# A change to a kernel

A Trainium2 kernel in raw Bass. Each change is traced through the code before it is run; then its result is given, and at the end why.

## The inputs

From the reference program:

~~~python
kernel_name = 'mk_macaron_d1_jaxref_r8_3c3bdf'
~~~

The reference program's inputs, by name, type and shape:

~~~text
L0_attn_x: float32 [1, 1024, 256]
L0_attn_Wq: float32 [256, 256]
L0_attn_bq: float32 [256]
L0_attn_Wk: float32 [256, 64]
L0_attn_bk: float32 [64]
L0_attn_Wv: float32 [256, 64]
L0_attn_bv: float32 [64]
L0_attn_Wo: float32 [256, 256]
L0_attn_bo: float32 [256]
L0_ffn_gate_w: float32 [16, 256]
L0_ffn_sgate_w: float32 [1, 256]
L0_ffn_w13: float32 [16, 352, 256]
L0_ffn_w2: float32 [16, 256, 176]
L0_ffn_shared_gate_up_w: float32 [1408, 256]
L0_ffn_shared_down_w: float32 [256, 704]
~~~

## The kernel

This version passes the check below. Parts that the changes do not touch are left out, as marked.

~~~python
import concourse.bass as bass
from concourse import mybir
from contextlib import ExitStack
F32, F16, BF16, I32 = mybir.dt.float32, mybir.dt.float16, mybir.dt.bfloat16, mybir.dt.int32
ALU, ACT, AX = mybir.AluOpType, mybir.ActivationFunctionType, mybir.AxisListType
P = 128
T, D = 1024, 256
TT = T // P
KC = D // P
NE, FE, FS = 16, 176, 704
TOPK = 4
FEXP = NE * FE
MX = FEXP // P
MT = -(-(FEXP + FS) // P)
FR = FEXP + FS - (MT - 1) * P
assert 2 * FR == P
NS = MT - MX
NX = T * 4 // P + NE - 1
FB = FE - P
WGU = 2 * KC * FE
WE_N = 2 * WGU + 4 * D
OFF_A, OFF_B = 2 * WGU, 2 * WGU + 2 * D
NST = 4
CAP = T + P
XR = D + NE + 2
NG_E = 4
WC = 3 * D
NG = NE + 1
# ... lines 29 to 34 stand in the diff
QKV = QW + 2 * KW
ROW = 32
GLO = P // ROW
GHI = NKV // GLO
EPS = 1e-5
WS = 64.0
NEG = -1.0e30
SCALE = HD ** -0.5
RING = 3
# ... lines 44 to 49 stand in the diff
    streams = [[], [], [], []]
    for t in range(-2, TT + 1):
        streams[1] += [("sp", t)] * (0 <= t < TT) + [("pj", t + 2)] * (t + 2 < TT) + [("kx", t - 1)] * (t >= 1)
    k, late = 0, []
    for i, t in enumerate(ORDER):
        streams[0].append(("q1", i))
        for h in range(NH):
# ... lines 57 to 69 left out
    for i, t in enumerate(ORDER):
        for g in range(GHI):
            for kt in range(t + 1):
                streams[3] += [("st", n, pair, 2 * i + g, g, kt, i) for pair in range(2)]
                if last:
                    streams[3].append(("pv",) + last)
                    if last[3] == ORDER[last[4]]:
# ... lines 77 to 82 left out
    def work(e):
        kind, t = e[0], e[1]
        if kind == "va":
            return [(DVE, 3.2)], []
        if kind == "pj":
            return [(PE, 1.0), (DVE, 1.2), (POOL, 1.8)], [("sp", t - 2)]
        if kind == "sp":
            return [(ACTE, 0.9), (DVE, 0.7)], [("pj", t)]
        if kind == "kx":
            return [(PE, 0.15), (ACTE, 1.1)], [("sp", t)]
        if kind == "q1":
            return [(PE, 0.5), (ACTE, 1.0)], [("kx", ORDER[t])]
        if kind == "m":
            cols = min(4, ORDER[e[2]] + 1 - 4 * e[4]) * P
# ... lines 97 to 101 left out
        if kind == "st":
            diag = e[5] == ORDER[e[6]]
# ... lines 104 to 115 left out
    free, done, ring, events, at = [0.0] * 4, {}, [0.0] * RING, [], [0] * 4
    def start(e):
        ops, after = work(e)
        begin = free[ops[0][0]]
        for a in after:
            if a[1] < 0:
                continue
            if a not in done:
                return None
            begin = max(begin, done[a])
# ... lines 126 to 128 left out
    while any(at[i] < len(streams[i]) for i in range(4)):
        ready = [(b, i) for i in range(4) if at[i] < len(streams[i])
                 for b in [start(streams[i][at[i]])] if b is not None]
        begin, i = min(ready)
        e = streams[i][at[i]]
        at[i] += 1
# ... lines 135 to 139 left out
        done[e if e[0] != "st" else e[:3]] = now
        if e[0] == "pv" and e[4] == ORDER[e[5]]:
            done[("last_pv", e[2])] = now
        if e[0] == "st" and e[2] == 1 and e[5] == ORDER[e[6]]:
            done[("last_st", e[3])] = now
# ... lines 145 to 148 left out
def staging_jobs():
    jobs = [("S", s) for s in range(NS)]
    for g, pairs in enumerate(((0, 2, 4), (6, 8, 10), (12, 14, 16), (18, 20))):
        jobs += [("P", m) for m in pairs] + [("A", g), ("B", g)]
    return jobs + [("Q", k) for k in range(KC)]
def expert_spans(m):
    f, out = m * P, []
    while f < (m + 1) * P:
        e, i = divmod(f, FE)
        n = min(FE - i, (m + 1) * P - f)
# ... lines 159 to 161 left out
def build(nc, x_in, w_in, gate_in, qkvo_in, bias_in, rope_in, ident_in, mask_in, out):
    ctx = ExitStack()
    with ctx:
        def sb(name, shape, dt):
            return ctx.enter_context(nc.sbuf_tensor(name, shape, dt))
        def sem(name):
            return ctx.enter_context(nc.semaphore(name))
# ... lines 169 to 171 left out
        acc_dram = [[nc.dram_tensor(f"acc_dram{f}{a}", (T + P, D), F32).ap() for a in range(2)] for f in range(2)]
        x_res = sb("x_res", [P, TT, D], F32)
        xT = sb("xT", [P, 2, KC, T], F16)
        W_sh = sb("W_sh", [P, 2, NS, WC], F16)
        W_ex = sb("W_ex", [P, NE, WE_N], F16)
# ... lines 177 to 211 left out
        qaug = R2[:, :].bitcast(F16).rearrange("p (t h r) -> p t h r", t=TT, r=ROW)
        acc = R2[:, :].rearrange("p (a t d) -> p a t d", a=2, t=TT)
        prob = R1[:, 0:4096].rearrange("p (s g n) -> p s g n", s=2, g=GLO)
        kT = sb("kT", [P, NKV, T], F16)
        stage = kT[:, :, :].rearrange("p g n -> p (g n)").bitcast(F32).rearrange("p (s n) -> p s n", s=NST)
# ... lines 217 to 228 left out
        zeros = rot_b[:, 0, 0:D]
# ... lines 230 to 240 left out
        o_hl = sb("o_hl", [P, 2, D], F16)
        oTT = sb("oTT", [P, 2, KC, P], F16)
        st = sb("st", [P, TT, 6], F32)
        mv = sb("mv", [P, TT, 2], F32)
        sd = sb("sd", [P, TT], F32)
        rs = sb("rs", [P, TT], F32)
# ... lines 247 to 252 stand in the diff
        top = sb("top", [P, TT, 8], F32)
        rest = sb("rest", [P, TT, NE + TOPK], F32)
        coef = sb("coef", [P, 4], F32)
        coef_of = sb("coef_of", [P, NE], F32)
        ones = sb("ones", [P, P], F16)
        below = sb("below", [P, P], F16)
# ... lines 259 to 264 left out
        s_w = [sem(f"s_w{i}") for i in range(NST)]
# ... lines 266 to 272 left out
        s_var = sem("s_var")
        s_sd = sem("s_sd")
# ... lines 275 to 289 left out
        s_zero = [sem(f"s_zero{f}") for f in range(2)]
# ... lines 291 to 305 left out
        s_sge = sem("s_sge")
        s_he = sem("s_he")
        s_hhie = sem("s_hhie")
        s_hloe = sem("s_hloe")
        s_hp = sem("s_hp")
        s_hTe = sem("s_hTe")
# ... lines 312 to 318 stand in the diff
        s_ready = sem("s_ready")
        s_xb = sem("s_xb")
        s_vals = sem("s_vals")
        s_swap = sem("s_swap")
        s_rot = sem("s_rot")
        s_qkhi = sem("s_qkhi")
# ... lines 325 to 327 left out
        s_m = sem("s_m")
# ... lines 329 to 336 left out
        jobs = staging_jobs()
# ... lines 338 to 343 left out
        def filled(eng, e):
            eng.wait_ge(s_fill[turn[e] % RING], turn[e] // RING + 1)
            return ring_bank[turn[e] % RING]
        def taken(eng, e):
            eng.wait_ge(s_free[turn[e] % RING], turn[e] // RING + 1)
        def free_of(e):
            return s_free[turn[e] % RING]
# ... lines 351 to 357 stand in the diff
            if kind == "S":
                return [(W_sh[:, part, i, :], src[:, 0:WC])]
            if kind == "Q":
                return [(qkvo_h[:, part, i, :], src[:, 0:QKV + D])]
            if kind == "P":
                out = []
                for half in range(2):
                    tile = src[:, half * 2 * D:(half + 1) * 2 * D].rearrange("p (u k n) -> p k u n", u=2, k=KC)
                    for e, f, c, n in expert_spans(i + half):
# ... lines 367 to 375 stand in the diff
            return range(first, first + counts[2 * s + c])
        job_of_tile = {1: 21, 3: 22, 5: 23, 7: 24, 13: 25, 15: 26}
        group_jobs = [max(j for j, job in enumerate(jobs) if job == ("B", g)) + 1 for g in range(NE // NG_E)]
        block = ctx.enter_context(nc.Block())
        w_rows = w_in.rearrange("m p n -> (m p) n")[:, 2 * D:3 * D]
        def load_job(eng, j):
            kind, i = jobs[j]
            to, done = stage[:, j % NST, :], s_w[j % NST]
            if kind == "S":
                eng.dma_start(to[:, 0:WC], w_in[MX + i]).then_inc(done, 16)
            elif kind == "Q":
                eng.dma_start(to[:, 0:QKV + D], qkvo_in[:, i, :]).then_inc(done, 16)
            elif kind == "P":
                eng.dma_start(to.rearrange("p (m n) -> p m n", m=2),
                              w_in[i:i + 2, :, 0:2 * D].rearrange("m p n -> p m n")).then_inc(done, 16)
            else:
                rows = w_rows[NG_E * i * FE:NG_E * (i + 1) * FE, :].rearrange("(e f) n -> f e n", e=NG_E)
                to = to.rearrange("p (e n) -> p e n", e=NG_E)
                if kind == "A":
# ... lines 395 to 401 stand in the diff
                n = f * NX + s
                if s == 0:
                    sp.wait_ge(s_tab, f + 1)
                    sp.wait_ge(s_pad, 16 * (NE * (f + 1) + 1))
                    sp.wait_ge(s_scat, 16 * NK * (f + 1))
                if n >= 8:
                    sp.wait_ge(s_xgp, n - 7)
                    sp.wait_ge(s_add[n % 2], adds_up_to(n - 8))
                r = sp.value_load(tab_r[0:1, s:s + 1], min_val=0, max_val=NE * CAP)
                sp.dma_start(row_f[:, n % 8, :], xg_dram[bass.ds(r, P), :]).then_inc(s_xg[n % 8], 16)
            def fill_pads(f):
                sp.wait_ge(s_pad_src, f + 1)
                if f == 0:
                    sp.dma_start(xg_dram[NE * CAP:NE * CAP + P, :], pad_f).then_inc(s_pad, 16)
                sp.wait_ge(s_tab_p, f + 1)
# ... lines 417 to 432 stand in the diff
                if t == TPC - 1:
                    sp.dma_start(ident[:], ident_in).then_inc(s_const, 16)
                    sp.dma_start(gate_f[:], gate_in).then_inc(s_const, 16)
                if t >= TT - 2:
                    load_job(sp, t - TT + 2)
            for j in range(2, NST):
                load_job(sp, j)
            sp.dma_start(maskf, mask_in).then_inc(s_late, 16)
# ... lines 441 to 462 stand in the diff
                nc.gpsimd.iota(e_row[:], pattern=[[CAP, NE]], base=1, channel_multiplier=0,
                               allow_small_or_imprecise_dtypes=True)
                nc.gpsimd.iota(step128[:], pattern=[[P, TT]], base=0, channel_multiplier=0,
                               allow_small_or_imprecise_dtypes=True)
                nc.gpsimd.iota(index[:], pattern=[[1, NX + 1]], base=0, channel_multiplier=0,
                               allow_small_or_imprecise_dtypes=True)
                nc.gpsimd.memset(ones[:], 1.0)
                nc.gpsimd.memset(zeros, 0.0).then_inc(s_pool, 1)
# ... lines 471 to 473 left out
            def attention_tiles(s):
                if s == 18:
                    pool.wait_ge(s_wlo, len(jobs))
                    nc.gpsimd.memset(kT[:, 0:NKV // 2, :].rearrange("p g n -> p (g n)").bitcast(F32), 0.0)
                elif s == 24:
                    nc.gpsimd.memset(kT[:, NKV // 2:NKV, :].rearrange("p g n -> p (g n)").bitcast(F32), 0.0)
# ... lines 480 to 485 stand in the diff
                    nc.gpsimd.memset(vals[:, :, :, HD:HD + 1], 1.0).then_inc(s_ready, 1)
            def pad_rows():
                nc.gpsimd.memset(pad_f[:, 0:D + NE], 0.0)
                nc.gpsimd.iota(pad_f[:, D + NE:XR].bitcast(I32), pattern=[[0, XR - D - NE]], base=T,
                               channel_multiplier=1).then_inc(s_pad_src, 1)
            def token_numbers():
                nc.gpsimd.iota(token, pattern=[[P, TT], [0, XR - D - NE]], base=0,
# ... lines 493 to 498 stand in the diff
            def scatter(f):
                pool.wait_ge(s_token, f + 1)
                pool.wait_ge(s_slot, f + 1)
                pool.wait_ge(s_xl[0], (2 * f + 1) * TPC)
                pool.wait_ge(s_xl[1], (2 * f + 1) * TPC)
                for t in range(TT):
                    for k in range(TOPK):
                        nc.gpsimd.indirect_dma_start(
                            xg_dram, bass.IndirectOffsetOnAxis(ap=slot[:, t, k:k + 1], axis=0),
                            row_f[:, t, :], None).then_inc(s_scat, 16)
            def add_up(f, s):
# ... lines 510 to 516 stand in the diff
                    acc_dram[f][n % 2], bass.IndirectOffsetOnAxis(ap=row_i[:, n % 8, D + NE:D + NE + 1], axis=0),
                    y_sb[:, n % 4, :], None, compute_op=ALU.add).then_inc(s_add[n % 2], 16)
            constants()
            token_numbers()
            pad_rows()
            low_parts(0)
            scatter(0)
# ... lines 524 to 531 stand in the diff
                if t >= 2:
                    pool.wait_ge(s_qklo, t - 1)
                cos = rope[:, 0, t, :].unsqueeze(1).to_broadcast([P, NH + NKV, HD])
                ra = rot_a[:, t % 2, :]
                nc.gpsimd.tensor_tensor(ra.rearrange("p (h d) -> p h d", d=HD),
                                        qkv[:, t % 2, 0:QW + KW].rearrange("p (h d) -> p h d", d=HD),
                                        cos, ALU.mult).then_inc(s_pool, 1)
                pool.wait_ge(s_pool, 3 + t)
                pool.wait_ge(s_swap, t + 1)
                nc.gpsimd.tensor_tensor(ra, ra, rot_b[:, t % 2], ALU.add).then_inc(s_rot, 1)
            pool.wait_ge(s_xn, 2 * TT)
            for t in range(TT):
                nc.gpsimd.tensor_tensor(x_res[:, t, :], x_res[:, t, :], bias[:, QKV:QKV + D],
                                        ALU.add).then_inc(s_xb, 1)
# ... lines 546 to 552 left out
        def _(act):
            def weights_high(j):
                act.wait_ge(s_w[j % NST], 16 * loads_up_to(j))
                parts = job_parts(j, 0)
                for to, src in parts:
                    ins = nc.scalar.activation(to, src, ACT.Copy, scale=WS)
                ins.then_inc(s_whi, 1)
                if j >= 1 and j + NST - 1 < len(jobs):
# ... lines 561 to 570 stand in the diff
                def evacuate(t):
# ... lines 572 to 590 stand in the diff
                if n >= 1:
                    act.wait_ge(s_v[c], n)
                nc.scalar.activation(sg[0:rows, c, :], bank[c][0:rows, :], ACT.Silu,
                                     scale=1.0 / WS).then_inc(s_sg[c], 1)
            def high(f, s, c):
                n, rows = f * NS + s, FR if s == NS - 1 else P
                act.wait_ge(s_v[c], n + 1)
                if n >= 2:
                    act.wait_ge(s_y[c], n - 1)
                nc.scalar.activation(hT[0:rows, 0, s % 2, c * CH:(c + 1) * CH], v[0:rows, s % 2, c, :],
# ... lines 601 to 607 left out
            def silu_expert(n):
                act.wait_ge(s_gue, n + 1)
                if n >= 2:
                    act.wait_ge(s_he, n - 1)
                nc.scalar.activation(sg_e[:, n % 2, :], gu_bank[n % 2][:, 0:FE], ACT.Silu,
                                     scale=1.0 / WS).then_inc(s_sge, 1)
            def high_expert(n):
                act.wait_ge(s_he, n + 1)
                if n >= 2:
                    act.wait_ge(s_hp, n - 1)
# ... lines 618 to 623 stand in the diff
                        silu(f, s, c)
                        if f == 0:
                            for j in jobs_of_position(s, c):
                                weights_high(j)
                        high(f, s, c)
                for s in range(-1, NX + 2):
                    n = f * NX + s
# ... lines 631 to 641 left out
            for e in events:
                kind, t = e[0], e[1]
                if kind == "sp":
                    act.wait_ge(s_rot, t + 1)
                    if t == 0:
                        act.wait_ge(s_ready, 2)
                    q = rot_a[:, t % 2, 0:QW].rearrange("p (h d) -> p h d", d=HD).unsqueeze(2)
                    k = rot_a[:, t % 2, QW:QW + KW].rearrange("p (h d) -> p h d", d=HD).unsqueeze(2)
                    nc.scalar.activation(qaug[:, t].rearrange("p h (a d) -> p h a d", d=HD)[:, :, 0:4:2, :],
                                         q.to_broadcast([P, NH, 2, HD]), ACT.Copy)
                    nc.scalar.activation(kaug[:, t].rearrange("p h (a d) -> p h a d", d=HD)[:, :, 0:2, :],
                                         k.to_broadcast([P, NKV, 2, HD]), ACT.Copy).then_inc(s_qkhi, 1)
                elif kind == "kx":
                    ps = filled(act, e)[:, 0:P].bitcast(F16).rearrange("p (a n) -> p a n", a=GHI)
                    for g in range(GLO):
                        rows = slice(ROW * g, ROW * (g + 1))
                        ins = nc.scalar.activation(kT[rows, g:NKV:GLO, t * P:(t + 1) * P], ps[rows], ACT.Copy)
                    ins.then_inc(free_of(e), 1)
                elif kind == "q1":
# ... lines 661 to 663 left out
                elif kind == "q2":
# ... lines 665 to 667 left out
                elif kind == "st":
                    n, pair = e[1], e[2]
                    act.wait_ge(s_st, 2 * n + pair + 1)
                    if n >= 2:
                        act.wait_ge(s_pv, n - 1)
                    nc.scalar.activation(prob[:, n % 2, 2 * pair:2 * pair + 2, :].rearrange("p g n -> p (g n)"),
                                         psum[:, 1024 * pair:1024 * (pair + 1)], ACT.Exp,
                                         scale=SCALE).then_inc(s_exp, 1)
                elif kind == "o":
# ... lines 677 to 681 left out
                elif kind == "f2a":
# ... lines 683 to 685 left out
                elif kind == "f2b":
# ... lines 687 to 689 left out
            layer_norm(2)
            ffn(1)
        @block.vector
        def _(dve):
            chain = [0]
            def link(ins):
                chain[0] += 1
# ... lines 697 to 709 stand in the diff
                    link(ins)
# ... lines 711 to 739 stand in the diff
                    if t > TPC:
                        low_part(t - 1)
                low_part(TT - 1)
            def router(f):
                dve.wait_ge(s_lg, f + 1)
                link(nc.vector.tensor_scalar(lg[:], bank[6][:, 0:TT * NG].rearrange("p (t e) -> p t e", t=TT),
                                             1.0 / WS, None, ALU.mult))
                link(nc.vector.tensor_reduce(mx[:], lg[:, :, 0:NE], axis=AX.X, op=ALU.max))
                nc.vector.tensor_tensor(lg[:, :, 0:NE], lg[:, :, 0:NE],
                                        mx[:, :].unsqueeze(2).to_broadcast([P, TT, NE]), ALU.subtract)
# ... lines 750 to 752 left out
                nc.vector.tensor_reduce(den[:, :, 0:1], ex[:, :, 0:NE], axis=AX.X, op=ALU.add)
                link(nc.vector.tensor_scalar(den[:, :, 1:2], ex[:, :, NE:NG], 1.0, None, ALU.add))
                link(nc.vector.reciprocal(rden[:], den[:]))
                link(nc.vector.tensor_tensor(pr[:, :, 0:NE], ex[:, :, 0:NE],
                                             rden[:, :, 0:1].to_broadcast([P, TT, NE]), ALU.mult))
                for t in range(TT):
                    ins = nc.vector.max(top[:, t, :], pr[:, t, :])
                link(ins)
                link(nc.vector.memset(top[:, :, TOPK:8], -1.0))
# ... lines 762 to 764 left out
                link(ins)
# ... lines 766 to 770 left out
                link(nc.vector.tensor_scalar(rden[:, :, 1], rden[:, :, 1], 0.5 / WS, None, ALU.mult))
            def chosen(keys, offset):
                at = rank[:, 0:TT * NE].rearrange("p (t e) -> p t e", t=TT)
                link(nc.vector.tensor_tensor(keys, at, offset.unsqueeze(1).to_broadcast([P, TT, NE]), ALU.add))
                link(nc.vector.scalar_tensor_tensor(out=keys, in0=rest[:, :, 0:NE], scalar=0.0, in1=keys,
                                                    op0=ALU.is_lt, op1=ALU.mult))
            def slots(f):
# ... lines 778 to 786 left out
                link(ins)
                nc.vector.tensor_scalar(slot[:], key8[:, :, 0:TOPK], -1.0, None, ALU.add).then_inc(s_slot, 1)
            def tables(f, piece):
                count, nx = rank[:, TT * NE:(TT + 1) * NE], NX + 1
                numbers = index[:].unsqueeze(2).to_broadcast([P, nx, NE])
                if piece == 1:
                    link(nc.vector.tensor_scalar(tab_f[:, 3, 0:NE], e_row[0:1], -1.0, None, ALU.add))
                    nc.vector.tensor_tensor(tab_p, tab_f[:, 3, 0:NE], count[0:1], ALU.add).then_inc(s_tab_p, 1)
                    link(nc.vector.tensor_tensor(over, count.unsqueeze(2).to_broadcast([P, NE, TT]),
                                                 step128[:].unsqueeze(1).to_broadcast([P, NE, TT]), ALU.is_gt))
                    link(nc.vector.tensor_reduce(tiles_e, over, axis=AX.X, op=ALU.add))
                    link(nc.vector.tensor_scalar(tiles_e, tiles_e, 1.0, None, ALU.max))
                    link(nc.vector.tensor_tensor_scan(ends, ones[:, 0:NE], tiles_e, 0.0, ALU.mult, ALU.add))
                    link(nc.vector.tensor_tensor(starts, ends, tiles_e, ALU.subtract))
                elif piece == 2:
                    nc.vector.tensor_tensor(past, numbers, ends.unsqueeze(1).to_broadcast([P, nx, NE]), ALU.is_ge)
                    link(nc.vector.tensor_tensor(begun, numbers, starts.unsqueeze(1).to_broadcast([P, nx, NE]),
                                                 ALU.is_ge))
                elif piece == 3:
                    link(nc.vector.tensor_tensor(whose, begun, past, ALU.subtract))
                    nc.vector.tensor_reduce(tab_f[:, 4, 0:nx], past[0:1], axis=AX.X, op=ALU.add)
                    link(nc.vector.tensor_tensor(begun[0:1], past[0:1],
                                                 tiles_e[0:1].unsqueeze(1).to_broadcast([1, nx, NE]), ALU.mult))
                else:
                    nc.vector.tensor_reduce(tab_f[:, 1, 0:nx], begun[0:1], axis=AX.X, op=ALU.add)
                    nc.vector.tensor_scalar(tab_e, tab_f[:, 4, 0:nx], NE - 1.0, None, ALU.min)
                    link(nc.vector.tensor_scalar(tab_f[:, 2, 0:nx], index[0:1], ends[0:1, NE - 1:NE], float(P),
                                                 ALU.is_lt, ALU.mult))
                    link(nc.vector.tensor_tensor(tab_f[:, 1, 0:nx], index[0:1], tab_f[:, 1, 0:nx], ALU.subtract))
                    link(nc.vector.tensor_tensor(tab_f[:, 1, 0:nx], tab_f[:, 1, 0:nx], tab_f[:, 2, 0:nx], ALU.mult))
                    nc.vector.scalar_tensor_tensor(out=tab_r, in0=tab_f[:, 4, 0:nx], scalar=float(CAP),
                                                   in1=tab_f[:, 1, 0:nx], op0=ALU.mult, op1=ALU.add).then_inc(s_tab, 1)
            def weights_low(j):
                dve.wait_ge(s_whi, j + 1)
                for (to, src), (hi, _) in zip(job_parts(j, 1), job_parts(j, 0)):
                    ins = nc.vector.scalar_tensor_tensor(out=to, in0=src, scalar=WS, in1=hi, op0=ALU.mult,
                                                         op1=ALU.subtract)
                ins.then_inc(s_wlo, 1)
            def gated(f, s, c):
                n, rows = f * NS + s, FR if s == NS - 1 else P
# ... lines 827 to 830 left out
                nc.vector.scalar_tensor_tensor(out=v[0:rows, s % 2, c, :], in0=up, scalar=1.0 / WS,
                                               in1=sg[0:rows, c, :], op0=ALU.mult, op1=ALU.mult).then_inc(s_v[c], 1)
            def low(f, s, c):
                n, rows = f * NS + s, FR if s == NS - 1 else P
                dve.wait_ge(s_hhi[c], n + 1)
                nc.vector.tensor_tensor(hT[0:rows, 1, s % 2, c * CH:(c + 1) * CH], v[0:rows, s % 2, c, :],
                                        hT[0:rows, 0, s % 2, c * CH:(c + 1) * CH],
                                        ALU.subtract).then_inc(s_hlo[c], 1)
            def shared_out(f, t):
                dve.wait_ge(s_y[t // TPC], (f + 1) * NS)
                nc.vector.scalar_tensor_tensor(out=x_res[:, t, :], in0=bank[4 + t // 2][:, (t % 2) * D:(t % 2 + 1) * D],
                                               scalar=rden[:, t, 1:2], in1=x_res[:, t, :], op0=ALU.mult,
                                               op1=ALU.add).then_inc(s_shared, 1)
            def gated_expert(n):
# ... lines 845 to 847 left out
                nc.vector.scalar_tensor_tensor(out=h_e[:, n % 2, :], in0=gu_bank[n % 2][:, FE:2 * FE], scalar=1.0 / WS,
# ... lines 849 to 854 left out
            def low_expert(n):
                dve.wait_ge(s_hhie, n + 1)
                nc.vector.tensor_tensor(h_hl[:, n % 2, 1, 0:FE], h_e[:, n % 2, :], h_hl[:, n % 2, 0, 0:FE],
# ... lines 858 to 862 left out
                                               in1=whose[:, s, :], op0=ALU.mult, op1=ALU.mult,
                                               accum_out=coef[:, n % 4:n % 4 + 1]).then_inc(s_coef, 1)
            def result_out(n):
                dve.wait_ge(s_ye, n + 1)
                dve.wait_ge(s_coef, n + 1)
                if n >= 4:
# ... lines 869 to 879 stand in the diff
                for s in range(NS):
                    for c in range(NC):
                        gated(f, s, c)
                        if (s, c) == (0, 0):
                            slots(f)
                        if f == 0:
# ... lines 886 to 898 left out
                link(nc.vector.memset(h_hl[:, :, :, FE:192], 0.0))
# ... lines 900 to 910 left out
                    if f == 0 and s in job_of_tile:
                        weights_low(job_of_tile[s])
            nc.vector.memset(pr[:, :, NE:NE + TOPK], -1.0)
            layer_norm(0)
            dve.wait_ge(s_ghi, 1)
            nc.vector.scalar_tensor_tensor(out=gate_h[:, 1], in0=gate_f[:], scalar=WS, in1=gate_h[:, 0],
# ... lines 917 to 923 stand in the diff
                if kind == "va":
                    for t in ORDER[:-2]:
                        taken(dve, ("f3", ORDER.index(t)))
                        ins = nc.vector.bn_stats(st[:, t, :], x_res[:, t, :])
                    link(ins)
                    for t in ORDER[:-2]:
                        nc.vector.bn_aggr(mv[:, t, :], st[:, t, :])
                elif kind == "pj":
# ... lines 932 to 934 left out
                    nc.vector.scalar_tensor_tensor(out=qkv[:, t % 2, :], in0=ps[:, 0:QKV], scalar=1.0 / WS,
                                                   in1=bias[:, 0:QKV], op0=ALU.mult,
                                                   op1=ALU.add).then_inc(free_of(e), 1)
                    taken(dve, e)
                    if t == 0:
                        dve.wait_ge(s_ready, 1)
# ... lines 941 to 944 left out
                    sin = rope[:, 1, t, :].rearrange("p (n e) -> p n e", e=2).unsqueeze(1)\
                        .to_broadcast([P, NH + NKV, HD // 2, 2])
                    nc.vector.tensor_tensor(rot_b[:, t % 2].rearrange("p (h n e) -> p h n e", n=HD // 2, e=2),
                                            x[:, :, :, ::-1], sin, ALU.mult).then_inc(s_swap, 1)
                elif kind == "sp":
# ... lines 950 to 952 left out
                    nc.vector.tensor_tensor(qaug[:, t, :, HD:2 * HD], q, qaug[:, t, :, 0:HD], ALU.subtract)
                    nc.vector.tensor_tensor(kaug[:, t, :, 2 * HD:3 * HD], k, kaug[:, t, :, 0:HD],
                                            ALU.subtract).then_inc(s_qklo, 1)
                elif kind == "m":
                    _, k, i, h, kc = e
                    t = ORDER[i]
# ... lines 959 to 961 left out
                    if (h % UH, kc) == (0, 0) and u >= 2:
                        dve.wait_ge(s_m, u - 1)
                    nc.vector.tensor_reduce(m_part[:, h, kc:kc + 1], ps[:, 0:n], axis=AX.X,
                                            op=ALU.max).then_inc(free_of(e), 1)
                elif kind == "mx":
                    u, t, h = t, ORDER[t // 2], slice(UH * (t % 2), UH * (t % 2 + 1))
                    taken(dve, last_m[u])
                    m_all = m_part[:, h, 0]
                    if t >= 4:
                        if u >= 1:
                            dve.wait_ge(s_m, u)
                        link(nc.vector.tensor_tensor(m_row[:], m_part[:, h, 0], m_part[:, h, 1], ALU.max))
                        m_all = m_row[:]
                    link(nc.vector.tensor_scalar(qaug[:, t, h, 24], m_all, -1.0, None, ALU.mult))
                    nc.vector.scalar_tensor_tensor(out=qaug[:, t, h, 25], in0=m_all, scalar=-1.0,
                                                   in1=qaug[:, t, h, 24], op0=ALU.mult,
                                                   op1=ALU.subtract).then_inc(s_m, 1)
                elif kind == "f1":
# ... lines 980 to 983 left out
                    link(nc.vector.reciprocal(o_rs[:, u % 2], ps[:, :, :, HD]))
# ... lines 985 to 987 left out
                    nc.vector.tensor_tensor(o, ps[:, :, :, 0:HD],
                                            o_rs[:, u % 2].unsqueeze(3).to_broadcast([P, GQ, GLO, HD]),
                                            ALU.mult).then_inc(free_of(e), 1)
                elif kind == "f2a":
                    dve.wait_ge(s_ohi, t + 1)
                    nc.vector.tensor_tensor(o_hl[:, 1], o_tok[:], o_hl[:, 0], ALU.subtract).then_inc(s_olo, 1)
                elif kind == "f3":
                    ps = filled(dve, e)
                    t = ORDER[t]
                    dve.wait_ge(s_xb, t + 1)
                    nc.vector.scalar_tensor_tensor(out=x_res[:, t, :], in0=ps[:, 0:D], scalar=1.0 / WS,
                                                   in1=x_res[:, t, :], op0=ALU.mult,
# ... lines 1000 to 1007 stand in the diff
                n = 0
                for k in range(k_parts):
                    for a, b in ((0, 0), (0, 1), (1, 0)):
                        ins = nc.tensor.matmul(o, stat(a, k), mov(b, k), start=first and n == 0,
                                               stop=last and n == 3 * k_parts - 1, **kw)
                        n += 1
                return ins
            def layer_norm(r, tiles=range(TT)):
                for t in tiles:
                    pe.wait_ge(s_xl[t // TPC], r * TPC + t % TPC + 1)
# ... lines 1018 to 1026 left out
            def gate_up(f, s, c):
# ... lines 1028 to 1032 left out
                for u in range(1 if s == NS - 1 else 2):
                    ins = split_product(
                        bank[2 * u + c][:, :],
                        lambda a, k: W_sh[:, a, s, (2 * u + k) * P:(2 * u + k + 1) * P],
                        lambda b, k: xT[:, b, k, c * CH:(c + 1) * CH], KC)
                ins.then_inc(s_gu[c], 1)
            def down(f, s, c):
                rows = FR if s == NS - 1 else P
                pe.wait_ge(s_hlo[c], f * NS + s + 1)
                for t in range(c * TPC, (c + 1) * TPC):
                    o = bank[4 + t // 2][:, (t % 2) * D:(t % 2 + 1) * D]
                    ins = split_product(o, lambda a, k: hT[0:rows, a, s % 2, t * P:(t + 1) * P],
                                        lambda b, k: W_sh[0:rows, b, s, 2 * D:3 * D], 1,
# ... lines 1046 to 1055 left out
            def expert_gate_up(f, s, e):
                n = f * NX + s
                if f == 0 and s < NE and s % NG_E == 0:
                    pe.wait_ge(s_wlo, group_jobs[s // NG_E])
# ... lines 1060 to 1062 left out
                ins = split_product(
                    gu_bank[n % 2][:, 0:2 * FE],
                    lambda a, k: xgT[:, n % 2, (a * KC + k) * P:(a * KC + k + 1) * P],
                    lambda b, k: W_ex[:, bass.ds(e, 1), b * WGU + k * 2 * FE:b * WGU + (k + 1) * 2 * FE]
# ... lines 1067 to 1079 left out
            def expert_down(f, s, e):
# ... lines 1081 to 1084 left out
                def rows(part, off, parts=P):
                    at = off + part * D
                    return W_ex[0:parts, bass.ds(e, 1), at:at + D].rearrange("p o n -> p (o n)")
                o, h = y_bank[n % 2][:, 0:D], hTe[:, n % 2, :]
                nc.tensor.matmul(o, h[:, 0:P], rows(0, OFF_A), start=True, stop=False)
                nc.tensor.matmul(o, h[:, 0:P], rows(1, OFF_A), start=False, stop=False)
                nc.tensor.matmul(o, h[:, P:2 * P], rows(0, OFF_A), start=False, stop=False)
                nc.tensor.matmul(o, h[0:64 + FB, 2 * P:3 * P], rows(0, OFF_B, 64 + FB), start=False, stop=False)
                nc.tensor.matmul(o, h[0:FB, 2 * P:3 * P], rows(1, OFF_B, FB), start=False,
                                 stop=True).then_inc(s_ye, 1)
            def ffn(f):
# ... lines 1096 to 1111 left out
                for t in range(TT):
                    later = TT - t
                    ins = nc.tensor.matmul(
                        bank[7][:, (t + 1) * NE:every].rearrange("p (t e) -> p t e", e=NE), ones[:],
                        sel[:, t, :].unsqueeze(1).to_broadcast([P, later, NE]),
# ... lines 1117 to 1128 left out
                for s in range(-1, NX + 2):
# ... lines 1130 to 1139 left out
                    if 1 <= s < NX + 1:
                        if s == 1:
                            pe.wait_ge(s_shared, f * TT + TPC)
# ... lines 1143 to 1146 left out
            def project(t, to):
                pe.wait_ge(s_xT, TT + t + 1)
                return split_product(to[:, 0:QKV], lambda a, k: xT[:, a, k, t * P:(t + 1) * P],
                                     lambda b, k: qkvo_h[:, b, k, 0:QKV], KC)
            layer_norm(1, range(TPC))
            pe.wait_ge(s_wlo, len(jobs))
            for t in range(2):
                project(t, ring_bank[t]).then_inc(s_fill[t], 1)
            layer_norm(1, range(TPC, TT))
            for e in events[2:]:
# ... lines 1157 to 1164 left out
                elif kind == "kx":
# ... lines 1166 to 1172 left out
                elif kind in ("q1", "q2"):
                    if kind == "q1":
                        t, groups = ORDER[t], range(GHI * GQ)
                        taken(pe, ("kx", t))
                    else:
                        pe.wait_ge(s_m, t + 1)
                        t, groups = ORDER[t // 2], range(GQ * (t % 2), GQ * (t % 2 + 1))
                    ps = out_bank.bitcast(F16)
                    for k, q in enumerate(groups):
                        ins = nc.tensor.transpose(ps[:, k * P:(k + 1) * P],
                                                  qaug[:, t, GLO * q:GLO * (q + 1), :].rearrange("p h r -> p (h r)"),
                                                  ident16[:])
                    ins.then_inc(full, 1)
                elif kind == "m":
                    _, k, i, h, kc = e
                    t = ORDER[i]
# ... lines 1189 to 1199 left out
                elif kind == "st":
                    _, n, pair, u, gh, kt, i = e
                    t = ORDER[i]
                    if n >= 1:
                        pe.wait_ge(s_exp, 2 * (n - 1) + pair + 1)
                    if kt == 0 and pair == 0:
                        taken(pe, ("q2", u))
                    for gl in (2 * pair, 2 * pair + 1):
                        ins = nc.tensor.matmul(bank[gl], kT[:, gh * GLO + gl, kt * P:(kt + 1) * P],
                                               qT2[:, u % 4, :, :], start=True, stop=kt != t)
                        if kt == t:
                            ins = nc.tensor.matmul(bank[gl].rearrange("p (j n) -> p j n", j=GQ), identb[:],
                                                   maskb[:, 1, :].unsqueeze(1).to_broadcast([P, GQ, P]),
                                                   start=False, stop=True)
                    ins.then_inc(s_st, 1)
                elif kind == "pv":
                    _, n, u, gh, kt, i = e
                    t = ORDER[i]
# ... lines 1218 to 1226 left out
                elif kind == "f1":
# ... lines 1228 to 1233 left out
                elif kind == "f2b":
# ... lines 1235 to 1242 left out
                elif kind == "f3":
# ... lines 1244 to 1260 left out
def program_and_arrays(np, bacc, x, Wq, bq, Wk, bk, Wv, bv, Wo, bo, gate_w, sgate_w, w13, w2, sgu, sdn):
# ... lines 1262 to 1264 left out
    def lhs(rows):
        full = np.zeros((MT * P, D), f32)
        full[:len(rows)] = rows
        return full.reshape(MT, P, KC, P).transpose(0, 3, 2, 1).reshape(MT, P, D)
    gate_rows = np.concatenate([w13[:, :FE].reshape(FEXP, D), sgu[:FS]])
    up_rows = np.concatenate([w13[:, FE:].reshape(FEXP, D), sgu[FS:]])
    down = np.zeros((MT * P, D), f32)
# ... lines 1272 to 1285 left out
    after = np.triu(np.full((P, P), NEG, f32), 1)
# ... lines 1287 to 1295 left out
~~~

## The check

Each version is built for the chip and then run in the instruction-level simulator with its race detector on. The run must end, and the outputs must be finite and agree with the reference within bounds. A version can fail by a data race, a semaphore race, a deadlock, NaN or inf, wrong values, a read of memory that it has not written, or a refusal by the build. The simulator fills memory that was never written with NaN and refuses most reads of bytes that still belong to an earlier tile. The race detector takes semaphore waits and drains, with what follows from them, as order. Queue order serves between TensorE's matmuls and transposes, except in the row-tile case below; on another engine it does not order a compute instruction's write after an earlier compute instruction's read, whatever the distance. It also counts as data races, when nothing orders them, two engines on one PSUM bank and 32-partition quadrant, reads included; two matmuls from different row tiles of one tiling mode into one bank and quadrant; and two Pool instructions in which different Q7 cores both read or both write the same 16 partitions, the cores being counted from each operand's start partition. A wait on an engine's compute instruction covers its earlier compute instructions. Most reads of SBUF or PSUM bytes last written under another tensor's name are refused, padding included.

## Change 1, to the kernel above

~~~diff
--- before.py
+++ after.py
@@ -29,6 +29,7 @@
 NC = 2
 CH = T // NC
 TPC = TT // NC
+NP = TT // 2
 NH, NKV, HD = 32, 8, 8
 GQ = NH // NKV
 QW, KW = NH * HD, NKV * HD
@@ -44,6 +45,8 @@
 ORDER = (2, 3, 7, 6, 5, 4, 1, 0)
 UH = NH // GHI
 AHEAD = 1
+LN_TILES = (TPC, 2, TT)
+LN_BASE = (0, 2, 6)
 RINGED = ("pj", "kx", "q1", "m", "q2", "f1", "f2b", "f3")
 def attention_schedule():
     PE, DVE, ACTE, POOL = range(4)
@@ -247,6 +250,7 @@
         lg = sb("lg", [P, TT, NG], F32)
         mx = sb("mx", [P, TT], F32)
         ex = sb("ex", [P, TT, NG], F32)
+        zeros2 = ex[:, :, :].rearrange("p t n -> p (t n)")[:, 0:P]
         den = sb("den", [P, TT, 2], F32)
         rden = sb("rden", [P, TT, 2], F32)
         pr = sb("pr", [P, TT, NE + TOPK], F32)
@@ -312,7 +316,8 @@
         s_ye = sem("s_ye")
         s_ysb = sem("s_ysb")
         s_add = [sem(f"s_add{i}") for i in range(2)]
-        s_acc = [sem(f"s_acc{h}") for h in range(2)]
+        s_acc = [sem(f"s_acc{g}") for g in range(NP)]
+        s_zero_src = sem("s_zero_src")
         s_comb = sem("s_comb")
         s_ident = sem("s_ident")
         s_out = sem("s_out")
@@ -351,7 +356,7 @@
         def adds_up_to(n):
             return 16 * (n // 2 + 1)
         def loads_up_to(j):
-            return sum(2 if jobs[i][0] == "B" else 1 for i in range(j % NST, j + 1, NST))
+            return j // NST + 1
         def job_parts(j, part):
             kind, i = jobs[j]
             src = stage[:, j % NST, :]
@@ -367,9 +372,10 @@
                         to = W_ex[:, e, part * WGU:(part + 1) * WGU].rearrange("p (k u f) -> p k u f", k=KC, u=2)
                         out += [(to[:, k, :, f:f + n], tile[:, k, :, c:c + n]) for k in range(KC)]
                 return out
-            rows, off = (P, OFF_A) if kind == "A" else (64 + FB, OFF_B)
-            return [(W_ex[0:rows, NG_E * i:NG_E * (i + 1), off + part * D:off + (part + 1) * D],
-                     src[0:rows].rearrange("p (e n) -> p e n", e=NG_E))]
+            rows, off = (P, OFF_A) if kind == "A" else (FB, OFF_B)
+            at = [0] if kind == "A" or part else [0, 64]
+            return [(W_ex[r:r + rows, NG_E * i:NG_E * (i + 1), off + part * D:off + (part + 1) * D],
+                     src[0:rows].rearrange("p (e n) -> p e n", e=NG_E)) for r in at]
         def jobs_of_position(s, c):
             counts = (1, 1, 1, 2, 2, 2, 2, 2, 2, 2, 2, 1)
             first = 1 + sum(counts[:2 * s + c])
@@ -395,7 +401,6 @@
                     eng.dma_start(to, rows[0:P]).then_inc(done, 16)
                 else:
                     eng.dma_start(to[0:FB], rows[P:FE]).then_inc(done, 16)
-                    eng.dma_start(to[64:64 + FB], rows[P:FE]).then_inc(done, 16)
         @block.sync
         def _(sp):
             def load_tokens(f, s):
@@ -417,16 +422,21 @@
                 for e in range(NE):
                     r = sp.value_load(tab_p[0:1, e:e + 1], min_val=0, max_val=NE * CAP - P)
                     sp.dma_start(xg_dram[bass.ds(r, P), :], pad_f).then_inc(s_pad, 16)
-            def clear(f, a):
-                sp.dma_start(acc_dram[f][a].rearrange("(t p) d -> p t d", p=P),
-                             zeros.unsqueeze(1).to_broadcast([P, TT + 1, D])).then_inc(s_zero[f], 16)
+            def clear_first(a):
+                sp.dma_start(acc_dram[0][a].rearrange("(t p) d -> p t d", p=P),
+                             zeros.unsqueeze(1).to_broadcast([P, TT + 1, D])).then_inc(s_zero[0], 16)
+            def clear_second(i):
+                a, half = i // 2, slice(i % 2 * P, (i % 2 + 1) * P)
+                sp.wait_ge(s_m, 2 * i + 1)
+                sp.dma_start(acc_dram[1][a][:, half].rearrange("(t p) d -> p t d", p=P),
+                             zeros2.unsqueeze(1).to_broadcast([P, TT + 1, P])).then_inc(s_zero[1], 16)
             def load_sums(f):
                 for n in (f * NX + NX - 2, f * NX + NX - 1):
                     sp.wait_ge(s_add[n % 2], adds_up_to(n))
-                for h in range(2):
+                for g in range(NP):
                     for a in range(2):
-                        rows = acc_dram[f][a][h * CH:(h + 1) * CH, :].rearrange("(t p) d -> p t d", p=P)
-                        sp.dma_start(acc[:, a, h * TPC:(h + 1) * TPC, :], rows).then_inc(s_acc[h], 16)
+                        rows = acc_dram[f][a][g * 2 * P:(g + 1) * 2 * P, :].rearrange("(t p) d -> p t d", p=P)
+                        sp.dma_start(acc[:, a, 2 * g:2 * g + 2, :], rows).then_inc(s_acc[g], 16)
             xv = x_in.rearrange("(t p) d -> t p d", p=P)
             for t in range(TT):
                 sp.dma_start(x_res[:, t, :], xv[t]).then_inc(s_x[t], 16)
@@ -441,22 +451,23 @@
             sp.dma_start(bias[:], bias_in).then_inc(s_late, 16)
             sp.dma_start(rope[:], rope_in).then_inc(s_late, 16)
             fill_pads(0)
-            for a in range(2):
-                clear(0, a)
             ov = out.rearrange("(t p) d -> p t d", p=P)
             for f in range(2):
                 if f:
+                    sp.wait_ge(s_zero_src, 1)
+                    for i in range(4):
+                        clear_second(i)
                     fill_pads(f)
                 for s in range(NX):
                     load_tokens(f, s)
-                    if f == 0 and s in (26, 32):
-                        clear(1, s // 32)
+                    if f == 0 and s in (3, 4):
+                        clear_first(s - 3)
                 load_sums(f)
-            for h in range(2):
-                half = slice(h * TPC, (h + 1) * TPC)
-                sp.wait_ge(s_comb, 2 + h + 1)
-                sp.dma_start(ov[:, half, :], x_res[:, half, :]).then_inc(s_out, 16)
-            sp.wait_ge(s_out, 32)
+            for g in range(NP):
+                pair = slice(2 * g, 2 * g + 2)
+                sp.wait_ge(s_comb, NP + g + 1)
+                sp.dma_start(ov[:, pair, :], x_res[:, pair, :]).then_inc(s_out, 16)
+            sp.wait_ge(s_out, 16 * NP)
         @block.gpsimd
         def _(pool):
             def constants():
@@ -480,6 +491,8 @@
                 elif s == 28:
                     nc.gpsimd.memset(kaug[:], 0.0)
                     nc.gpsimd.memset(vals[:], 0.0).then_inc(s_pool, 1)
+                elif s == 30:
+                    nc.gpsimd.memset(zeros2, 0.0).then_inc(s_zero_src, 1)
                 elif s == 32:
                     pool.wait_ge(s_pool, 2)
                     nc.gpsimd.memset(kaug[:, :, :, 24:26], 1.0)
@@ -493,6 +506,9 @@
                                channel_multiplier=1).then_inc(s_token, 1)
             def low_parts(r):
                 for t in range(TPC):
+                    if r == 1 and t == 2:
+                        pool.wait_ge(s_comb, NP)
+                        nc.gpsimd.memset(qaug[:, :, :, 24:32], 0.0).then_inc(s_ready, 1)
                     pool.wait_ge(s_xh, r * TT + t + 1)
                     nc.gpsimd.tensor_tensor(x_hl[:, t, 1, :], xn[:, t, :], x_hl[:, t, 0, :],
                                             ALU.subtract).then_inc(s_xl[0], 1)
@@ -510,7 +526,7 @@
                 n = f * NX + s
                 pool.wait_ge(s_ysb, n + 1)
                 if s == 0:
-                    pool.wait_ge(s_zero[f], 32)
+                    pool.wait_ge(s_zero[f], 64 if f else 32)
                 if n >= 2:
                     pool.wait_ge(s_add[n % 2], adds_up_to(n - 2))
                 nc.gpsimd.indirect_dma_start(
@@ -524,8 +540,6 @@
             for s in range(NX):
                 add_up(0, s)
                 attention_tiles(s)
-            pool.wait_ge(s_comb, 2)
-            nc.gpsimd.memset(qaug[:, :, :, 24:32], 0.0).then_inc(s_ready, 1)
             low_parts(1)
             for t in range(TT):
                 taken(pool, ("pj", t))
@@ -561,10 +575,10 @@
                     act.wait_ge(s_wlo, j)
                     load_job(act, j + NST - 1)
             def layer_norm(r):
-                def deviation(h, tiles=TPC):
-                    act.wait_ge(s_var, 2 * r + h + 1)
-                    half = slice(h * TPC, h * TPC + tiles)
-                    nc.scalar.activation(sd[:, half], mv[:, half, 1], ACT.Sqrt).then_inc(s_sd, 1)
+                def deviation(g):
+                    act.wait_ge(s_var, LN_BASE[r] + g + 1)
+                    part = slice(g * LN_TILES[r], (g + 1) * LN_TILES[r])
+                    nc.scalar.activation(sd[:, part], mv[:, part, 1], ACT.Sqrt).then_inc(s_sd, 1)
                 def high_part(t):
                     act.wait_ge(s_xn, r * TT + t + 1)
                     nc.scalar.activation(x_hl[:, t, 0, :], xn[:, t, :], ACT.Copy).then_inc(s_xh, 1)
@@ -572,19 +586,23 @@
                     act.wait_ge(s_xps, r * TT + t + 1)
                     ps = bank[t % 4][:, 0:256].bitcast(F16).rearrange("p (a k n) -> p a k n", a=2, k=KC)
                     nc.scalar.activation(xT[:, :, :, t * P:(t + 1) * P], ps, ACT.Copy).then_inc(s_xT, 1)
-                deviation(0, TT if r == 2 else TPC)
+                deviation(0)
                 for t in range(TPC):
                     high_part(t)
+                    if r == 1 and t % 2:
+                        deviation(t // 2 + 1)
                 if r == 0:
                     act.wait_ge(s_const, N_CONST)
                     nc.scalar.activation(gate_h[:, 0], gate_f[:], ACT.Copy, scale=WS).then_inc(s_ghi, 1)
                     weights_high(0)
-                if r < 2:
+                if r == 0:
                     deviation(1)
                 for t in range(TT):
                     evacuate(t)
                     if t + TPC < TT:
                         high_part(t + TPC)
+                    if r == 1 and t == 0:
+                        deviation(NP - 1)
             def silu(f, s, c):
                 n, rows = f * NS + s, FR if s == NS - 1 else P
                 act.wait_ge(s_gu[c], n + 1)
@@ -618,6 +636,8 @@
                 nc.scalar.activation(h_hl[:, n % 2, 0, 0:FE], h_e[:, n % 2, :], ACT.Copy).then_inc(s_hhie, 1)
             def ffn(f):
                 act.wait_ge(s_d, f + 1)
+                if f:
+                    act.wait_ge(s_zero[1], 64)
                 nc.scalar.activation(ex[:], lg[:], ACT.Exp).then_inc(s_ex, 1)
                 for s in range(NS):
                     for c in range(NC):
@@ -697,13 +717,14 @@
                 ins.then_inc(s_dve, 1)
                 dve.wait_ge(s_dve, chain[0])
             def layer_norm(r):
-                def statistics(h):
-                    tiles = range(h * TPC, (h + 1) * TPC) if r < 2 else ORDER[-2:]
+                size = LN_TILES[r]
+                def statistics(g):
+                    tiles = range(g * size, (g + 1) * size) if r < 2 else ORDER[-2:]
                     for t in tiles:
                         if r == 0:
                             dve.wait_ge(s_x[t], 16)
                         elif r == 1:
-                            dve.wait_ge(s_comb, h + 1)
+                            dve.wait_ge(s_comb, g + 1)
                         else:
                             taken(dve, ("f3", ORDER.index(t)))
                         ins = nc.vector.bn_stats(st[:, t, :], x_res[:, t, :])
@@ -711,29 +732,41 @@
                     for t in tiles:
                         ins = nc.vector.bn_aggr(mv[:, t, :], st[:, t, :])
                     link(ins)
-                    var = mv[:, h * TPC:(h + 1) * TPC, 1] if r < 2 else mv[:, :, 1]
+                    var = mv[:, g * size:(g + 1) * size, 1]
                     nc.vector.tensor_scalar(var, var, EPS, None, ALU.add).then_inc(s_var, 1)
                 def normalise(t):
-                    if t == 0 or (t == TPC and r < 2):
-                        h = t // TPC
-                        dve.wait_ge(s_sd, 2 * r + h + 1)
-                        half = slice(t, t + TPC if r < 2 else TT)
-                        link(nc.vector.reciprocal(rs[:, half], sd[:, half]))
+                    if t % size == 0:
+                        g = t // size
+                        dve.wait_ge(s_sd, LN_BASE[r] + g + 1)
+                        part = slice(t, t + size)
+                        link(nc.vector.reciprocal(rs[:, part], sd[:, part]))
                     nc.vector.tensor_scalar(xn[:, t, :], x_res[:, t, :], mv[:, t, 0:1], rs[:, t:t + 1],
                                             ALU.subtract, ALU.mult).then_inc(s_xn, 1)
                 def low_part(t):
                     dve.wait_ge(s_xh, r * TT + t + 1)
                     nc.vector.tensor_tensor(x_hl[:, t, 1, :], xn[:, t, :], x_hl[:, t, 0, :],
                                             ALU.subtract).then_inc(s_xl[1], 1)
+                if r == 1:
+                    for g in range(NP):
+                        combine(0, g)
+                        statistics(g)
+                        if g:
+                            normalise(2 * g - 2)
+                            normalise(2 * g - 1)
+                    normalise(TT - 2)
+                    for t in range(TPC, TT - 1):
+                        low_part(t)
+                        if t == TPC:
+                            normalise(TT - 1)
+                    low_part(TT - 1)
+                    return
                 statistics(0)
                 if r == 0:
                     dve.wait_ge(s_const, N_CONST)
                     nc.vector.tensor_copy(ident16[:], ident[:]).then_inc(s_ident, 1)
                 for t in range(TPC):
                     normalise(t)
-                if r == 1:
-                    combine(0, 1)
-                if r < 2:
+                if r == 0:
                     statistics(1)
                 for t in range(TPC, TT):
                     normalise(t)
@@ -869,11 +902,11 @@
                     dve.wait_ge(s_add[n % 2], adds_up_to(n - 4))
                 nc.vector.tensor_scalar(y_sb[:, n % 4, :], y_bank[n % 2][:, 0:D], coef[:, n % 4:n % 4 + 1], None,
                                         ALU.mult).then_inc(s_ysb, 1)
-            def combine(f, h):
-                half = slice(h * TPC, (h + 1) * TPC)
-                dve.wait_ge(s_acc[h], 32 * (f + 1))
-                link(nc.vector.tensor_tensor(x_res[:, half, :], x_res[:, half, :], acc[:, 0, half, :], ALU.add))
-                nc.vector.tensor_tensor(x_res[:, half, :], x_res[:, half, :], acc[:, 1, half, :],
+            def combine(f, g):
+                pair = slice(2 * g, 2 * g + 2)
+                dve.wait_ge(s_acc[g], 32 * (f + 1))
+                link(nc.vector.tensor_tensor(x_res[:, pair, :], x_res[:, pair, :], acc[:, 0, pair, :], ALU.add))
+                nc.vector.tensor_tensor(x_res[:, pair, :], x_res[:, pair, :], acc[:, 1, pair, :],
                                         ALU.add).then_inc(s_comb, 1)
             def ffn(f):
                 router(f)
@@ -917,7 +950,6 @@
                                            op0=ALU.mult, op1=ALU.subtract).then_inc(s_glo, 1)
             weights_low(0)
             ffn(0)
-            combine(0, 0)
             layer_norm(1)
             for e in events:
                 kind, t = e[0], e[1]
@@ -1000,8 +1032,8 @@
                                                    op1=ALU.add).then_inc(free_of(e), 1)
             layer_norm(2)
             ffn(1)
-            combine(1, 0)
-            combine(1, 1)
+            for g in range(NP):
+                combine(1, g)
         @block.tensor
         def _(pe):
             def split_product(o, stat, mov, k_parts, first=True, last=True, **kw):
~~~

### Trace

1. The diff, hunk by hunk.
- Constants: `NP` = 4, `LN_TILES` = (4, 2, 8), `LN_BASE` = (0, 2, 6).
- `zeros2` names the first 128 of the 136 floats per partition of `ex`.
- `s_acc` grows to four semaphores; `s_zero_src` is new.
- `loads_up_to(j)` becomes `j // NST + 1`.
- `job_parts` for "B" converts 48 partitions, to rows 0:48 and, for part 0, also rows 64:112.
- `load_job` drops the second "B" DMA.
- SP: `clear_first`, `clear_second`, paired `load_sums`, paired output stores.
- Pool: memset of `zeros2` at s = 30; the `qaug` memset moves into `low_parts(1)`; `add_up` waits for 64 on `s_zero[1]`.
- ACT: `deviation` per group; `ffn(1)` waits `s_zero[1]`.
- DVE: layer norm 1 interleaves `combine`, statistics and normalise; `combine` works on pairs of tiles.

2. Layer norm counts. Round 0 has groups 0 and 1, so `s_var` and `s_sd` reach 2. Round 1 has four groups, waits 3, 4, 5, 6. Round 2 has one group of 8 tiles, wait 7. `mv[:, g * size:(g + 1) * size, 1]` is 0:8 for round 2. These agree.

3. Can round 1 deadlock? DVE does combine 0, statistics 0, combine 1, statistics 1, then normalise 0 and 1 after `s_sd` 3. ACT does `deviation(0)`, `high_part(0)`, `high_part(1)`, `deviation(1)`. DVE's normalise 2 needs `s_sd` 4, which `deviation(1)` gives after `s_xn` 10, already reached. Normalise 4 needs 5, given after `high_part(3)`, needing `s_xn` 12, also reached.
ACT then runs `evacuate(0)`, `high_part(4)`, `deviation(3)`. `evacuate(0)` needs the PE transpose of tile 0, hence Pool's `low_parts(1)` at t = 0, which comes before Pool's wait at t = 2. That wait, `s_comb` 4, is met by combine 3, ahead of normalise 6. Normalise 7 follows `low_part(4)`, which needs only `high_part(4)`. The printed lines form no cycle; the inner PE waits are left out.

4. Are the small operands ordered on DVE? `link(ins)` covers `bn_aggr` before the mean is read, and `link(nc.vector.reciprocal(...))` covers `rs`. `statistics(g)` waits `s_comb` g + 1 before reading the combined pair. Other groups touch disjoint tiles. This closes.

5. `acc` and `qaug` share R2. `load_sums` gives each `s_acc[g]` two increments of 16 per pass, matching `32 * (f + 1)`. Can Pool's memset of `qaug[:, :, :, 24:32]` meet a combine read? It waits `pool.wait_ge(s_comb, NP)`, which follows all four combines. `s_ready` becomes 1 at s = 32 and 2 here, and ACT waits for 2 before its `qaug` copies. The last stores wait for `s_comb` 5 to 8 and end at `s_out` 64. Closed.

6. First clears. `clear_first(0)` and `(1)` are issued after tile loads 3 and 4. Those have n < 8, so they do not wait for `s_xgp` or adds. Can `add_up(0, 0)`, which waits `s_zero[0]` 32, block them? Nothing they need comes from an add, so it cannot. The source `zeros` was set before `pad_rows`, and SP waits `s_pad_src` 1 in `fill_pads(0)`, which covers the earlier Pool memset.

7. Second clears. Pool at s = 30 has passed `s_ysb` 31, so DVE is past the printed router reads of `ex`. SP waits `s_zero_src` 1, then `s_m` 1, 3, 5, 7, of the sixteen increments in attention. Each DMA writes 128 of 256 columns, and the four cover both accumulators. ACT overwrites `ex` only after `act.wait_ge(s_zero[1], 64)`. Any wait on `s_zero[1]` inside the omitted start of the "pj" branch cannot be examined, so no verdict rests on it. The printed lines close.

8. Staging counts. Every job now has exactly one DMA, so slot j % 4 has received `j // 4 + 1` of them by job j. For B0, j = 10, the count is 3 and the wait is 48. Correct.

9. Operands of the "B" jobs. ACT reads partitions 0:48 and writes 64:112, start quadrant 0 to start quadrant 2. Both starts are on quadrant boundaries, and the shapes match. `weights_low` zips one part-1 entry with two part-0 entries, so it stops after rows 0:48, and `rows(1, OFF_B, FB)` reads just those 48. The low part closes.

10. Which high-part rows does the matmul read? `expert_down` issues `h[0:64 + FB, 2 * P:3 * P]` against `rows(0, OFF_B, 64 + FB)`. FB = 176 - 128 = 48, so both operands span partitions 0:112. The new writes at `OFF_B` for part 0 are 0:48 and 64:112. Who writes 48:64?

11. The other writers of `W_ex` are these. "P" jobs write columns below `2 * WGU`, which is `OFF_A`. "A" jobs write `OFF_A` to `OFF_A + 2 * D`, ending exactly at `OFF_B`. "B" part 1 writes from `OFF_B + D` on. None touches rows 48:64 of columns `OFF_B:OFF_B + D`.
Before the change, rows = 64 + FB = 112 made the copy itself cover them. Its source rows 48:64 were stage bytes left by an earlier job: B0 is job 10 in slot 2, whose last occupant was job 6, a "P" job that fills 128 partitions and all 1024 columns. B1 is job 15 in slot 3, preceded by "P" job 11. Those weights were arbitrary but finite, so no memset of `W_ex` was required, and the diff adds none. Constant and setup lines are partly left out, so a hidden memset cannot be excluded; nothing printed shows one.

12. Does the stationary side make the gap harmless? `link(nc.vector.memset(h_hl[:, :, :, FE:192], 0.0))` zeroes columns 176:192 of each half. That puts zeros on rows 48:64 of the third transposed block, between the 48 high-tail rows and the 48 low-tail rows. The contraction still multiplies those zeros by the weights, and 0 × NaN is NaN. Unwritten SBUF is NaN in the simulator. `W_ex` is its own tensor, so no earlier data lies there under this name.

13. Extent: the fourth matmul of `expert_down` accumulates into `y_bank[n % 2]`. For n = 0 every one of the 256 output columns takes sixteen NaN products. `result_out` multiplies by `coef`, and the accumulating DMA puts NaN in `acc_dram`. This is on every schedule, before the attention changes are reached.

14. Weighing. The semaphore counts, clears, layer norm order and R2 reuse close on printed waits. The certain fault on the printed lines is the uncovered strip, partitions 48:64 of the "B" high weights, first met at the first expert's down product. The cause is a read of unwritten bytes; since such bytes are filled with NaN, the expected first sign is NaN in that product. The forecast is failure by NaN, with a refusal as an unwritten read the nearest alternative, and a hidden memset of the strip the only way to a pass.

Verdict before the run: it produces NaN or inf (chance of passing: 17 in 100).

### Result

The version read memory that it had not written, or went out of bounds.

~~~text
RuntimeError: Attempt to read data for sbuf tensor W_ex (id: 9) accessed memory that's partially uninitialized
~~~

## Trying a fix

Steps 10 to 12 found this fault. The message's `W_ex` is partially uninitialized in the strip 48:64 that `rows(0, OFF_B, 64 + FB)` reads, because `job_parts` now uses `FB` rows. The repair here writes finite values there and keeps both parts equally tall for `weights_low`.

~~~diff
--- before.py
+++ after.py
@@ -373,5 +373,5 @@
                         out += [(to[:, k, :, f:f + n], tile[:, k, :, c:c + n]) for k in range(KC)]
                 return out
-            rows, off = (P, OFF_A) if kind == "A" else (FB, OFF_B)
+            rows, off = (P, OFF_A) if kind == "A" else (64, OFF_B)
             at = [0] if kind == "A" or part else [0, 64]
             return [(W_ex[r:r + rows, NG_E * i:NG_E * (i + 1), off + part * D:off + (part + 1) * D],
~~~

The copies now fill rows 0:64 and 64:128, covering all 112 rows read. Stage rows 48:64 hold finite weights of an earlier "P" job in every "B" slot: jobs 6, 11, 16, and 16 again. They meet the zeros of `h_hl`. The existing `s_w` and `s_wlo` waits order these reads, and the single DMA stays. The remaining risk is a fault hidden behind this one, such as a left-out wait on `s_zero[1]`. Chance of passing: 80 in 100.

The patched version passed the check.

The passing run confirms that filling rows 48:64 closes the fault, and that no left-out wait on `s_zero[1]`, such as the forecast feared, blocks the run. It was not run on a chip. The patch cures the fault, since staged weights now reach the strip. It gives up the exact `FB`-row copies: the upper high-part entry also fills rows 112:128, which the down product does not read. The single DMA stays.

## Why change 1 failed

The deciding rule is the check's: a plain matmul's read of unwritten bytes is refused, whatever the other operand holds. Before the change one copy of `64 + FB` rows covered the gap between the two tails, so the zeroed columns `FE:192` of `h_hl` met defined, finite weights.

On a chip the strip holds earlier contents. Zero times finite is harmless, but a NaN or infinity pattern would spoil the result.

The trace in hindsight. The cause was right, but the form of failure was not. Steps 10 and 11 decided it and hold. Step 13 is false at "every one of the 256 output columns takes sixteen NaN products": the run raised an error on the read itself. For the same reason it is false at "the accumulating DMA puts NaN in `acc_dram`". Step 14 is false at "the expected first sign is NaN in that product": the first sign was the refusal, which it ranked only second. The result settles the doubt about a hidden memset of the strip: none covered it. Step 3 left the inner PE waits and step 7 the omitted start of the "pj" branch unseen; the patched version keeps both pieces of code and its pass clears them for the check. Recounted, the job slots, semaphore counts and FB agree with the code. No second fault showed.

To carry over. When a copy that spanned a padding gap is split into exact pieces, compare the union of written partitions with every matmul's full contraction range. Zeros in the other operand do not excuse a matmul's read of an unwritten strip, which the checker refuses before any NaN can appear.
